# A change to a kernel

A Trainium2 kernel in Tile. Each change is traced through the code before it is run; then its result is given, and at the end why.

## The kernel

This version passes the check below. Parts that the changes do not touch are left out, as marked.

~~~python
import math
from contextlib import ExitStack
import concourse.bass as bass
import concourse.tile as tile
from concourse import bass_isa, mybir
# ... lines 6 to 11 stand in the diff
AX = mybir.AxisListType
PSUM = bass.MemoryType.PSUM
DRAM = bass.MemoryType.DRAM
P = 125
D = 256
EPS = 1e-5
BIG = 1e30
class Ctx:
    def __init__(self, tc, n, e, cpool):
        self.tc, self.nc, self.N, self.E = tc, tc.nc, n, e
        self.NT = n // P
        assert self.NT * P == n
        self.groups = [(g, min(4, self.NT - g)) for g in range(0, self.NT, 4)]
        self.T = -(-e // 1024) * 8
        nc = self.nc
        self.ident = cpool.tile([128, 128], F32, name="ident")
        make_identity(nc, self.ident)
        self.ones_row = cpool.tile([1, 128], F32, name="ones_row")
        nc.vector.memset(self.ones_row, 1.0)
        self.ones_col = cpool.tile([128, 1], F32, name="ones_col")
        nc.vector.memset(self.ones_col, 1.0)
        self.eps = cpool.tile([128, 1], F32, name="eps")
        nc.vector.memset(self.eps, EPS)
        self.bd = cpool.tile([128, 128], F32, name="bd")
        nc.vector.memset(self.bd, 0.0)
        for b in range(4):
            nc.vector.memset(self.bd[b * 32 : b * 32 + 32, b * 32 : b * 32 + 32], 1.0)
def pools(k, stack, sbuf=(), psum=()):
    out = []
    for name, bufs in sbuf:
        out.append(stack.enter_context(k.tc.tile_pool(name=name, bufs=bufs)))
    for name, bufs in psum:
        out.append(stack.enter_context(k.tc.tile_pool(name=name, bufs=bufs, space=PSUM)))
    return out
def load_w(k, pool, w, name):
    kk, m = w.shape
    t = pool.tile([128, kk // 128, m], F32, name=name, tag=name)
    k.nc.sync.dma_start(t, w.rearrange("(c p) m -> p c m", p=128))
    return t
def load_col(k, pool, b, name):
    m = b.shape[0]
    t = pool.tile([128, m // 128], F32, name=name, tag=name)
    k.nc.sync.dma_start(t, b.rearrange("(c p) -> p c", p=128))
    return t
def load_row(k, pool, b, name):
    m = b.shape[0]
    t = pool.tile([1, m], F32, name=name, tag=name)
    k.nc.sync.dma_start(t, b.rearrange("(a m) -> a m", a=1))
    return t
def tok(ap):
    return ap.rearrange("(i p) d -> p i d", p=P)
def ln_stats(k, pool, src):
    nc = k.nc
    st = pool.tile([P, k.NT, 6], F32, name="ln_st", tag="ln_st")
# ... lines 66 to 77 left out
def ln_to_T(k, pool, pp, src, dstT, g=None, b=None, keep=None):
    nc = k.nc
    mv, rs = ln_stats(k, pool, src)
    for g0, ng in k.groups:
# ... lines 82 to 88 left out
        for c in range(2):
# ... lines 90 to 94 left out
            dst = dstT[:, c, g0 * P : (g0 + ng) * P]
# ... lines 96 to 101 left out
def row_matmul(k, ps, lhs, w, bias, n_chunks):
    nc = k.nc
    for c in range(n_chunks):
        nc.tensor.matmul(ps, lhs(c), w(c), start=(c == 0), stop=(bias is None and c == n_chunks - 1))
    if bias is not None:
        nc.tensor.matmul(ps, k.ones_row[:, :P], bias, start=False, stop=True)
def mlp(k, hp, pp, xT, w1, b1, w2, b2, func, add):
    nc = k.nc
    nj = w1.shape[2] // 128
    for g0, ng in k.groups:
        cols = slice(g0 * P, (g0 + ng) * P)
        hid = hp.tile([128, nj, 4 * P], F32, name="hid", tag="hid")
        for j in range(nj):
            ps = pp.tile([128, 512], F32, name="mm", tag="mm")
# ... lines 116 to 129 left out
def last_of_equals(k, pp, wp, f, w, a):
    nc = k.nc
    for t0 in range(0, k.T, 4):
        row = pp.tile([128, 512], F32, name="row", tag="row")
        for u in range(4):
            nc.tensor.transpose(
                row[:, u * 128 : u * 128 + 128],
                f[:, t0 + u : t0 + u + 1].to_broadcast([128, 128]), k.ident,
            )
        for u in range(4):
            junk = wp.tile([128, 128], F32, name="junk", tag="junk")
            nc.vector.scalar_tensor_tensor(
                junk, row[:, u * 128 : u * 128 + 128], f[:, t0 + u : t0 + u + 1], w,
                op0=ALU.is_equal, op1=ALU.mult, accum_out=a[:, t0 + u : t0 + u + 1],
            )
def edge_prep(k, dram, keep, src, dst):
    nc, N, T, E = k.nc, k.N, k.T, k.E
    counts = dram.tile([N * N + 128, 1], F32, name="counts")
    idx = dram.tile([128, 4, T], I32, name="idx")
    dstc = dram.tile([128, T], F32, name="dstc")
    full, rem = E // T, E % T
    mult = keep.tile([128, T], F32, name="mult")
    spot = keep.tile([128, T], I32, name="spot")
    with ExitStack() as st:
        p1, wp, pp = pools(k, st, [("edge", 1), ("edge_w", 3)], [("edge_ps", 4)])
        zero = p1.tile([P, N], F32, name="zero")
        nc.gpsimd.memset(zero, 0.0)
        cells = counts[0 : N * N, :].rearrange("(i p s) one -> i p (s one)", i=k.NT, p=P)
        for i in range(k.NT):
            nc.sync.dma_start(cells[i], zero)
        nc.sync.dma_start(counts[N * N : N * N + 128, :].rearrange("s one -> one s"), zero[0:1, :128])
        sd = p1.tile([128, 2, T], I32, name="sd")
        nc.vector.memset(sd, 0)
        for a, arr in enumerate((src, dst)):
            nc.sync.dma_start(sd[:full, a], arr[0 : full * T].rearrange("(p t) -> p t", t=T))
            if rem:
                nc.sync.dma_start(
                    sd[full : full + 1, a, :rem], arr[full * T : E].rearrange("(p t) -> p t", p=1)
                )
        nc.sync.dma_start(idx[:, 0:2, :], sd)
        sf = p1.tile([128, 2, T], F32, name="sf")
        nc.vector.tensor_copy(sf, sd)
        pad = p1.tile([128, T], F32, name="pad")
        nc.gpsimd.iota(
            pad, pattern=[[1, T]], base=0, channel_multiplier=T, allow_small_or_imprecise_dtypes=True
        )
        nc.vector.tensor_scalar(pad, pad, float(E), None, op0=ALU.is_ge)
        own_n = p1.tile([128, 1], F32, name="own_n")
        own_nn = p1.tile([128, 1], F32, name="own_nn")
        nc.gpsimd.iota(
            own_n, pattern=[[0, 1]], base=N, channel_multiplier=1, allow_small_or_imprecise_dtypes=True
        )
        nc.gpsimd.iota(
            own_nn, pattern=[[0, 1]], base=N * N, channel_multiplier=1,
            allow_small_or_imprecise_dtypes=True,
        )
        dm = p1.tile([128, T], F32, name="dm")
        fm = p1.tile([128, T], F32, name="fm")
        nc.vector.scalar_tensor_tensor(fm, sf[:, 1], float(N), sf[:, 0], op0=ALU.mult, op1=ALU.add)
        nc.vector.scalar_tensor_tensor(fm, pad, own_nn, fm, op0=ALU.mult, op1=ALU.add)
        nc.vector.scalar_tensor_tensor(dm, pad, own_n, sf[:, 1], op0=ALU.mult, op1=ALU.add)
        nc.sync.dma_start(dstc, dm)
        w = p1.tile([128, 128], F32, name="w")
        ji = p1.tile([128, 128], I32, name="ji")
        nc.gpsimd.iota(ji, pattern=[[1, 128]], base=0, channel_multiplier=-1)
        nc.vector.tensor_scalar(w, ji, 0.0, 1023.0, op0=ALU.is_gt, op1=ALU.mult)
        nc.vector.tensor_scalar_add(w, w, 1.0)
        def spots(f, own, a, out):
            nc.vector.tensor_scalar(pad, a, 1023.5, None, op0=ALU.is_lt)
            nc.vector.scalar_tensor_tensor(pad, f, own, pad, op0=ALU.subtract, op1=ALU.mult)
            nc.vector.tensor_scalar(out, pad, own, None, op0=ALU.add)
        last_of_equals(k, pp, wp, fm, w, mult)
        spots(fm, own_nn, mult, spot)
        a = p1.tile([128, T], F32, name="a")
        ix = p1.tile([128, 2, T], I32, name="ix")
        last_of_equals(k, pp, wp, dm, w, a)
        spots(dm, own_n, a, ix[:, 0])
        nc.vector.tensor_copy(ix[:, 1], dm)
        nc.sync.dma_start(idx[:, 2:4, :], ix)
    for t in range(T):
        nc.gpsimd.indirect_dma_start(
            out=counts, out_offset=bass.IndirectOffsetOnAxis(ap=spot[:, t : t + 1], axis=0),
# ... lines 212 to 217 stand in the diff
    with ExitStack() as st:
        big, wts, wp, hp, pp, cx = pools(
            k, st, [("m_big", 1), ("m_w", 2), ("m_work", 2), ("m_hid", 2)], [("m_ps", 2), ("m_cx", 1)]
        )
        y = big.tile([P, NT, D], F32, name="y")
        for g0, ng in k.groups:
            nc.sync.dma_start(y[:, g0 : g0 + ng], tok(x)[:, g0 : g0 + ng])
        hT = big.tile([128, 2, N], F32, name="hT")
        kT = big.tile([128, 2, N], F32, name="kT")
        mv, rs = ln_stats(k, wp, y)
        for i in range(NT):
            ln_tile(k, y[:, i], y[:, i], mv, rs, i)
        def add(i, ps):
            nc.vector.tensor_tensor(y[:, i], ps, y[:, i], op=ALU.add)
        for l in range(4):
            g1 = load_col(k, wts, a["ln1_g"][l], "g1")
            e1 = load_col(k, wts, a["ln1_b"][l], "e1")
            wk = load_w(k, wts, a["Wk"][l], "wk")
            wqv = wts.tile([128, 2, 2 * D], F32, name="wqv", tag="wqv")
            nc.sync.dma_start(wqv[:, :, :D], a["Wq"][l].rearrange("(c p) m -> p c m", p=128))
            nc.sync.dma_start(wqv[:, :, D:], a["Wv"][l].rearrange("(c p) m -> p c m", p=128))
            wo = load_w(k, wts, a["Wo"][l], "wo")
            bo = load_row(k, wts, a["bo"][l], "bo")
            g2 = load_col(k, wts, a["ln2_g"][l], "g2")
            e2 = load_col(k, wts, a["ln2_b"][l], "e2")
            w1 = load_w(k, wts, a["W1"][l], "w1")
            b1 = load_col(k, wts, a["b1"][l], "b1")
            w2 = load_w(k, wts, a["W2"][l], "w2")
            b2 = load_row(k, wts, a["b2"][l], "b2")
            ln_to_T(k, wp, pp, y, hT, g1, e1)
            kmx = wp.tile([128, 2], F32, name="kmx", tag="kmx")
            ksum = wp.tile([128, 2], F32, name="ksum", tag="ksum")
            for c in range(2):
                for g0, ng in k.groups:
                    cols = slice(g0 * P, (g0 + ng) * P)
                    ps = pp.tile([128, 512], F32, name="mm", tag="mm")
                    for ci in range(2):
                        nc.tensor.matmul(
                            ps[:, : ng * P], wk[:, ci, c * 128 : c * 128 + 128], hT[:, ci, cols],
                            start=(ci == 0), stop=(ci == 1),
                        )
                    nc.scalar.copy(kT[:, c, cols], ps[:, : ng * P])
                nc.vector.tensor_reduce(kmx[:, c : c + 1], kT[:, c], axis=AX.X, op=ALU.max)
            nc.vector.tensor_scalar_mul(kmx, kmx, -scale)
            for c in range(2):
                nc.scalar.activation(
                    kT[:, c], kT[:, c], AF.Exp, bias=kmx[:, c : c + 1], scale=scale,
                    accum_out=ksum[:, c : c + 1],
                )
            nc.vector.reciprocal(ksum, ksum)
            ctx = [cx.tile([128, 512], F32, name=f"cx{c}", tag=f"cx{c}") for c in range(2)]
            for g0, ng in k.groups:
# ... lines 270 to 273 left out
                for j in range(ng):
                    cols = slice((g0 + j) * P, (g0 + j + 1) * P)
                    ps = pp.tile([128, 512], F32, name="mm", tag="mm")
# ... lines 277 to 303 left out
                for c in range(2):
                    pq = pp.tile([128, 512], F32, name="tp", tag="tp")
# ... lines 306 to 326 left out
        for g0, ng in k.groups:
            nc.sync.dma_start(tok(y_out)[:, g0 : g0 + ng], y[:, g0 : g0 + ng])
def l0_conv(k, hT, counts, a, n):
    nc, N, NT = k.nc, k.N, k.NT
    with ExitStack() as st:
        big, wts = pools(k, st, [("c_big", 1), ("c_w", 1)])
        qT = big.tile([128, 2, N], F32, name="qT")
        kT = big.tile([128, 2, N], F32, name="kT")
        v = big.tile([P, NT, D], F32, name="v")
        ws = load_w(k, wts, a[f"w{n}s"], "ws")
        bs = load_col(k, wts, a[f"b{n}s"], "bs")
        gam = load_col(k, wts, a[f"g{n}"], "gam")
        bet = load_col(k, wts, a[f"be{n}"], "bet")
        with ExitStack() as s2:
# ... lines 341 to 348 left out
            for g0, ng in k.groups:
                cols = slice(g0 * P, (g0 + ng) * P)
                for c in range(2):
                    for w, dst in ((wq, qT), (wk, kT)):
                        ps = pp.tile([128, 512], F32, name="mm", tag="mm")
# ... lines 354 to 358 left out
                        if w is wq:
                            nc.scalar.activation(
                                dst[:, c, cols], ps[:, : ng * P], AF.Identity,
                                bias=bq[:, c : c + 1], scale=0.125,
# ... lines 363 to 375 left out
        with ExitStack() as s2:
            cp, mp, pm, ptp, wp, ps_s, ps_t, ps_o = pools(
# ... lines 378 to 381 left out
            cells = counts[0 : N * N, :].rearrange("(i p s) one -> i p (s one)", i=NT, p=P)
            gpairs = [k.groups[i : i + 2] for i in range(0, len(k.groups), 2)]
            flat = 0
            for i in range(NT):
                blk = slice(i * P, i * P + P)
                cnt = cp.tile([P, N], F32, name="cnt", tag="cnt")
# ... lines 388 to 391 left out
                for m in range(2):
# ... lines 393 to 398 left out
                    for hh in range(2):
                        rows = slice(hh * 64, hh * 64 + 64)
# ... lines 401 to 403 left out
                        for gi, pair in enumerate(gpairs):
                            s = ps_s.tile([P, 2, 512], F32, name="s", tag="s")
                            for b, (g0, ng) in enumerate(pair):
                                nc.tensor.matmul(
                                    s[:, b, : ng * P], qT[rows, m, blk],
                                    kT[rows, m, g0 * P : (g0 + ng) * P], start=True, stop=True,
                                )
                            same = len(pair) == 2 and pair[0][1] == pair[1][1]
                            for b, (g0, ng) in enumerate(pair):
                                if same and b:
                                    continue
                                nb = 2 if same else 1
                                cols = slice(g0 * P, (g0 + nb * ng) * P)
                                at = gi * 2 + b
                                nc.vector.tensor_tensor_reduce(
                                    out=p[:, cols].rearrange("p (b c) -> p b c", b=nb),
                                    in0=s[:, b : b + nb, : ng * P],
                                    in1=msk[:, cols].rearrange("p (b c) -> p b c", b=nb),
                                    scale=1.0, scalar=-3e38, op0=ALU.add, op1=ALU.max,
                                    accum_out=mx[:, at : at + 1],
# ... lines 424 to 427 left out
                        nc.vector.tensor_reduce(nm, mx[:, : len(k.groups)], axis=AX.X, op=ALU.max)
                        nc.vector.tensor_scalar_mul(nm, nm, -1.0)
                        nc.scalar.activation(p, p, AF.Exp, bias=nm, scale=1.0)
                        den = wp.tile([P, 1], F32, name="den", tag="den")
                        nc.vector.scalar_tensor_tensor(
                            p, p, 1.0, cnt, op0=ALU.mult, op1=ALU.mult, accum_out=den
                        )
                        nc.vector.tensor_scalar_max(den, den, 1e-30)
                        nc.vector.reciprocal(den, den)
                        dg = wp.tile([P, P], F32, name="dg", tag="dg")
                        nc.vector.tensor_scalar_mul(dg, k.ident[:P, :P], den)
                        for g0, ng in k.groups:
                            pt = ps_t.tile([P, 512], F32, name="pt", tag="pt")
                            for j in range(ng):
                                nc.tensor.matmul(
                                    pt[:, j * P : j * P + P], p[:, (g0 + j) * P : (g0 + j + 1) * P],
                                    dg, start=True, stop=True,
                                )
                            pts = ptp.tile([P, 4 * P], F32, name="pts", tag="pts")
                            flat += 1
                            if flat % 3 == 0:
                                nc.vector.tensor_copy(pts[:, : ng * P], pt[:, : ng * P])
                            else:
                                nc.scalar.copy(pts[:, : ng * P], pt[:, : ng * P])
                            for j in range(ng):
                                nc.tensor.matmul(
                                    o[rows, :P], v[:, g0 + j, h * 64 : h * 64 + 64],
                                    pts[:, j * P : j * P + P], start=False,
                                    stop=(g0 + j == NT - 1), skip_group_check=True,
                                )
                    nc.scalar.activation(
# ... lines 459 to 482 stand in the diff
        hT = big.tile([128, 2, k.N], F32, name="hT")
        with ExitStack() as s2:
            wp, pp = pools(k, s2, [("g_w", 2)], [("g_ps", 2)])
# ... lines 486 to 493 stand in the diff
                ym = wp.tile([P, 4, D], F32, name="ym", tag="ym")
                nc.sync.dma_start(ym[:, :ng], tok(y_mix)[:, g0 : g0 + ng])
                for j in range(ng):
                    i = g0 + j
                    ps = pp.tile([128, 512], F32, name="tp", tag="tp")
                    for c in range(2):
                        nc.tensor.transpose(
                            ps[:P, c * 128 : c * 128 + 128], hT[:, c, i * P : i * P + P], k.ident
                        )
                    nc.vector.tensor_tensor(xcur[:, i], ps[:P, :D], xcur[:, i], op=ALU.add)
                    nc.gpsimd.tensor_tensor(xcur[:, i], xcur[:, i], ym[:, j], op=ALU.add)
def l0_ffn(k, xcur, a):
    nc, N, NT = k.nc, k.N, k.NT
    NE = 16
    with ExitStack() as st:
        big, one, wts, wp, hp, pp = pools(
            k, st, [("f_big", 1), ("f_one", 1), ("f_w", 2), ("f_wk", 2), ("f_hid", 2)], [("f_ps", 2)]
        )
        acc = big.tile([P, NT, D], F32, name="acc")
        xT = big.tile([128, 2, N], F32, name="xT")
        ln_to_T(k, wp, pp, xcur, xT, keep=acc)
        gw = load_w(k, one, a["gate_w"], "gw")
        gb = load_row(k, one, a["gate_b"], "gb")
        b2 = one.tile([NE, D], F32, name="b2")
        nc.sync.dma_start(b2, a["b2"])
        b1 = one.tile([128, NE, 4], F32, name="b1")
        nc.sync.dma_start(b1, a["b1"].rearrange("e (c p) -> p e c", p=128))
        lg = one.tile([P, NT, NE], F32, name="lg")
        for i in range(NT):
            ps = pp.tile([128, 512], F32, name="o", tag="o")
            row_matmul(
# ... lines 525 to 528 left out
        nc.gpsimd.iota(
            io, pattern=[[1, NE]], base=-64, channel_multiplier=0, allow_small_or_imprecise_dtypes=True
        )
        iob = io.unsqueeze(1).to_broadcast([P, NT, NE])
# ... lines 533 to 535 left out
        for r in range(2):
            nc.vector.tensor_reduce(mx[r], lg, axis=AX.X, op=ALU.max)
            nc.vector.tensor_tensor(
                oh[r], lg, mx[r].unsqueeze(2).to_broadcast([P, NT, NE]), op=ALU.is_equal
            )
            nc.vector.tensor_tensor(oh[r], oh[r], iob, op=ALU.mult)
            nc.vector.tensor_reduce(at, oh[r], axis=AX.X, op=ALU.min)
            nc.vector.tensor_tensor(
                oh[r], iob, at.unsqueeze(2).to_broadcast([P, NT, NE]), op=ALU.is_equal
            )
            if r == 0:
                nc.vector.scalar_tensor_tensor(lg, oh[0], -BIG, lg, op0=ALU.mult, op1=ALU.add)
# ... lines 548 to 574 left out
        gam = one.tile([P, D], F32, name="gam")
        nc.sync.dma_start(gam, a["gamma"].partition_broadcast(P))
        bet = one.tile([P, D], F32, name="bet")
# ... lines 578 to 584 left out
def segment_max(k, dram, idx_s, idx_d, dstc, alpha):
    nc, tc, N, T = k.nc, k.tc, k.N, k.T
    amax = dram.tile([N + 128, 8], F32, name="amax")
    with ExitStack() as st:
        one, wp, pp = pools(k, st, [("s_one", 1), ("s_wk", 2)], [("s_ps", 2)])
# ... lines 590 to 622 left out
                    junk = wp.tile([128, 128], F32, name="junk", tag="junk")
# ... lines 624 to 644 left out
    nc, tc, N, NT, T, E = k.nc, k.tc, k.N, k.NT, k.T, k.E
# ... lines 646 to 652 left out
        (one,) = pools(k, st, [("e_one", 1)])
        ix = one.tile([128, 4, T], I32, name="ix")
        nc.sync.dma_start(ix, idx)
        dstc = one.tile([128, T], F32, name="dstc")
# ... lines 657 to 662 left out
            zero = pw.tile([P, NT, D + 8], F32, name="zero")
# ... lines 664 to 678 left out
                sq = wp.tile([P, 4, D], F32, name="sq", tag="sq")
# ... lines 680 to 683 left out
                        ps = pp.tile([128, 512], F32, name="mm", tag="mm")
# ... lines 685 to 696 left out
        full = E // T
# ... lines 698 to 763 left out
        nc.gpsimd.partition_all_reduce(gx, gm, channels=128, reduce_op=bass_isa.ReduceOp.max)
# ... lines 765 to 768 left out
        nc.vector.tensor_reduce(low, alpha, axis=AX.X, op=ALU.min)
        nc.vector.tensor_scalar(low, low, -50.0 / inv, None, op0=ALU.is_lt)
        flag = one.tile([128, 1], F32, name="flag")
        nc.gpsimd.partition_all_reduce(flag, low, channels=128, reduce_op=bass_isa.ReduceOp.max)
        fi = one.tile([128, 1], I32, name="fi")
        nc.vector.tensor_copy(fi, flag)
        cond = nc.values_load(fi[0:1, 0:1], min_val=0, max_val=1)
        with tc.If(cond > 0):
            segment_max(k, dram, ix[:, 2], ix[:, 3], dstc, alpha)
        nc.scalar.activation(alpha, alpha, AF.Exp, scale=inv)
# ... lines 779 to 788 left out
                eq = wp.tile([128, 4, 128], F32, name="eq", tag="eq")
# ... lines 790 to 803 left out
                    ps = pp.tile([128, 512], F32, name="mm", tag="mm")
# ... lines 805 to 832 left out
    sq = wp.tile([P, 8, 32], F32, name="un_sq", tag="un_sq")
# ... lines 834 to 848 left out
def l1_mix(k, xT, xcur, a):
    nc, NT, N = k.nc, k.NT, k.N
    s = 32.0 ** 0.25
    W = 11 * 33
    with ExitStack() as st:
        one, wp = pools(k, st, [("q_one", 1), ("q_wk", 2)])
# ... lines 855 to 876 left out
                    ps = pp.tile([128, 2, 128], F32, name="mm", tag="mm")
# ... lines 878 to 919 left out
        with ExitStack() as s2:
            op, pp, pq = pools(k, s2, [("q_op2", 2)], [("q_ps2", 2), ("q_psq", 2)])
            for i in range(NT):
                tokc = slice(i * P, i * P + P)
                ps = pp.tile([128, 512], F32, name="mm", tag="mm")
# ... lines 925 to 933 left out
                tp = pp.tile([128, 512], F32, name="mm", tag="mm")
# ... lines 935 to 939 left out
                qT = wp.tile([128, 2, P], F32, name="qT", tag="qT")
                nc.scalar.copy(qT.rearrange("p c n -> p (c n)"), tp[:, : 2 * P])
                y = wp.tile([P, 8, 33], F32, name="y", tag="y")
                lin = pp.tile([128, 512], F32, name="mm", tag="mm")
# ... lines 944 to 954 left out
                for h in range(8):
                    c, hh = h // 4, h % 4
                    rows = slice(hh * 32, hh * 32 + 32)
                    r = pq.tile([P, 3, 512], F32, name="r", tag="r")
                    for b in range(3):
                        nc.tensor.matmul(
                            r[:, b, :W], qT[rows, c], m2[c][rows, b], start=True, stop=True,
                            tile_position=(hh * 32, 0),
# ... lines 963 to 981 left out
                tp = pp.tile([128, 512], F32, name="mm", tag="mm")
# ... lines 983 to 989 left out
                po = pp.tile([128, 512], F32, name="mm", tag="mm")
                row_matmul(k, po[:P, :D], lambda ci: zT[:, ci], lambda ci: wpr[:, ci, :], bpr, 2)
                nc.vector.tensor_tensor(xcur[:, i], po[:P, :D], xcur[:, i], op=ALU.add)
def l1_ffn(k, dram, xcur, a, out):
    nc, NT, N = k.nc, k.NT, k.N
# ... lines 995 to 997 left out
    with ExitStack() as st:
        big, one, wp, hp, pp = pools(
            k, st, [("d_big", 1), ("d_one", 1), ("d_wk", 2), ("d_hid", 2)], [("d_ps", 2)]
        )
        xl = big.tile([P, NT, D], F32, name="xl")
        xT = big.tile([128, 2, N], F32, name="xT")
        w1 = load_w(k, one, a["w1"], "w1")
        w2 = load_w(k, one, a["w2"], "w2")
        b1 = load_col(k, one, a["b1"], "b1")
        b2 = load_row(k, one, a["b2"], "b2")
        wr = load_w(k, one, a["wr"], "wr")
        br = load_row(k, one, a["br"], "br")
        ln_to_T(k, wp, pp, xcur, xT, keep=xl)
        for i in range(NT):
            nc.gpsimd.tensor_tensor(xcur[:, i], xcur[:, i], xl[:, i], op=ALU.add)
        row = one.tile([1, N], F32, name="row")
        for g0, ng in k.groups:
            cols = slice(g0 * P, (g0 + ng) * P)
            ps = pp.tile([128, 512], F32, name="tp", tag="tp")
            for c in range(2):
                nc.tensor.matmul(
                    ps[0:1, : ng * P], wr[:, c, :], xT[:, c, cols], start=(c == 0), stop=(c == 1)
                )
            nc.vector.tensor_scalar(row[:, cols], ps[0:1, : ng * P], br, None, op0=ALU.add)
# ... lines 1022 to 1026 left out
        before = one.tile([P, P], F32, name="before")
        ji = one.tile([P, P], I32, name="ji")
        nc.gpsimd.iota(ji, pattern=[[1, P]], base=0, channel_multiplier=-1)
        nc.vector.tensor_scalar(before, ji, 0.0, None, op0=ALU.is_lt)
        cnt = one.tile([P, NT, 4], F32, name="cnt")
        nc.vector.memset(cnt, 0.0)
        junk = one.tile([P, N], F32, name="junk")
        ones = one.tile([P, N], F32, name="ones")
        nc.gpsimd.memset(ones, 1.0)
        for i in range(NT):
            wi = w[:, i : i + 1]
            spans = [(0, i * P, ALU.is_ge, ones), (i * P, N, ALU.is_gt, ones)]
            for b, (lo, hi, op, m) in enumerate(spans):
                if lo < hi:
                    nc.vector.scalar_tensor_tensor(
                        junk[:, lo:hi], all_w[:, lo:hi], wi, m[:, lo:hi], op0=op, op1=ALU.mult,
                        accum_out=cnt[:, i, b : b + 1],
                    )
            dgs = slice(i * P, i * P + P)
            nc.vector.scalar_tensor_tensor(
                junk[:, dgs], all_w[:, dgs], wi, before, op0=ALU.is_equal, op1=ALU.mult,
                accum_out=cnt[:, i, 2:3],
            )
        rank = one.tile([P, NT], F32, name="rank")
        nc.vector.tensor_reduce(rank, cnt, axis=AX.X, op=ALU.add)
        nc.vector.scalar_tensor_tensor(w, rank, kk - 0.5, w, op0=ALU.is_lt, op1=ALU.mult)
        def add(i, ps):
            nc.vector.scalar_tensor_tensor(
                xcur[:, i], ps, w[:, i : i + 1], xcur[:, i], op0=ALU.mult, op1=ALU.add
# ... lines 1056 to 1080 stand in the diff
        with ExitStack() as s2:
            (big,) = pools(k, s2, [("l1_xT", 1)])
            xT = big.tile([128, 2, n], F32, name="xT1")
            with ExitStack() as s3:
                wp, pp = pools(k, s3, [("l1_w", 2)], [("l1_ps", 2)])
                ln_to_T(k, wp, pp, xcur, xT)
            l1_gnn(k, dram, xT, xcur, idx, dstc, a["edge_attr_64"], sub("L1_gnn_"))
            show("g1", xcur)
# ... lines 1089 to 1094 stand in the diff
def kernel(**inputs):
    import numpy as _np
    import concourse.bacc as _bacc
    import concourse.tile as _tile
    from concourse import mybir as _mybir
    from concourse.bass_utils import run_bass_kernel_spmd as _run
    nc = _bacc.Bacc("TRN2", target_bir_lowering=False, num_devices=1)
    arrays, args = {}, {}
    for name, a in inputs.items():
        if name in _SKIP:
            continue
        if name.startswith("L1_") and name.split("_", 2)[2] in _TURN:
            a = _np.transpose(a)
        a = _np.ascontiguousarray(a)
        arrays[f"in_{name}_dram"] = a
        args[name] = nc.dram_tensor(f"in_{name}_dram", a.shape, _mybir.dt.from_np(a.dtype), kind="ExternalInput").ap()
    outs = []
    for i, (shape, dtype) in enumerate(_OUTS):
        dt = _mybir.dt.from_np(_np.dtype(dtype))
        outs.append(nc.dram_tensor(f"out_{i}_dram", shape, dt, kind="ExternalOutput").ap())
    with _tile.TileContext(nc) as tc:
        gps_kernel(tc, args, *outs)
# ... lines 1117 to 1119 left out
~~~

## The check

Each version is built for the chip and then run in the instruction-level simulator with its race detector on. The run must end, and the outputs must be finite and agree with the reference within bounds. A version can fail by a data race, a semaphore race, a deadlock, NaN or inf, wrong values, a read of memory that it has not written, or a refusal by the build. The simulator fills memory that was never written with NaN and refuses most reads of bytes that still belong to an earlier tile. Tile gives a tile its slot at its first write; tiles of one tag take their slots in the order in which the code first writes them, while other ready work may be reordered; a deadlock over slots is found when the kernel is built. The race detector takes semaphore waits and drains, with what follows from them, as order. Queue order serves between TensorE's matmuls and transposes, except in the row-tile case below; on another engine it does not order a compute instruction's write after an earlier compute instruction's read, whatever the distance. It also counts as data races, when nothing orders them, two engines on one PSUM bank and 32-partition quadrant, reads included; two matmuls from different row tiles of one tiling mode into one bank and quadrant; and two Pool instructions in which different Q7 cores both read or both write the same 16 partitions, the cores being counted from each operand's start partition. A wait on an engine's compute instruction covers its earlier compute instructions. Most reads of SBUF or PSUM bytes last written under another tensor's name are refused, padding included.

## Change 1, to the kernel above

~~~diff
--- before.py
+++ after.py
@@ -6,6 +6,7 @@
 from concourse.bass import ds
 from concourse.masks import make_identity
 F32 = mybir.dt.float32
+BF16 = mybir.dt.bfloat16
 I32 = mybir.dt.int32
 AF = mybir.ActivationFunctionType
 ALU = mybir.AluOpType
@@ -212,6 +213,145 @@
             in_=mult[:, t : t + 1], in_offset=None, compute_op=ALU.add,
         )
     return counts, idx, dstc
+def split_rows(lo, hi):
+    mid = lo + (hi - lo) // 16 * 16
+    return [(a, b) for a, b in ((lo, mid), (mid, hi)) if a < b]
+def after(k, ins, others):
+    for other in others:
+        k.tc.add_manual_dep(
+            ins.ins, other.ins.name,
+            mybir.DependencyInfo(mybir.DependencyClass.Sync, mybir.DependencyReason.DATA),
+            reason="rows of the table",
+        )
+HALO = 64
+def edge_index(k, dram, src, dst):
+    nc, N, T, E = k.nc, k.N, k.T, k.E
+    idx = dram.tile([128, 4, T], I32, name="idx")
+    dstc = dram.tile([128, T], F32, name="dstc")
+    full, rem = E // T, E % T
+    with ExitStack() as st:
+        p1, wp, pp = pools(k, st, [("edge", 1), ("edge_w", 3)], [("edge_ps", 4)])
+        sd = p1.tile([128, 2, T], I32, name="sd")
+        nc.vector.memset(sd, 0)
+        for a, arr in enumerate((src, dst)):
+            for lo, hi in split_rows(0, full):
+                nc.sync.dma_start(
+                    sd[lo:hi, a], arr[lo * T : hi * T].rearrange("(p t) -> p t", t=T)
+                )
+            if rem:
+                nc.sync.dma_start(
+                    sd[full : full + 1, a, :rem], arr[full * T : E].rearrange("(p t) -> p t", p=1)
+                )
+        nc.sync.dma_start(idx[:, 0:2, :], sd)
+        pad = p1.tile([128, T], F32, name="pad")
+        nc.gpsimd.iota(
+            pad, pattern=[[1, T]], base=0, channel_multiplier=T, allow_small_or_imprecise_dtypes=True
+        )
+        nc.vector.tensor_scalar(pad, pad, float(E), None, op0=ALU.is_ge)
+        own_n = p1.tile([128, 1], F32, name="own_n")
+        nc.gpsimd.iota(
+            own_n, pattern=[[0, 1]], base=N, channel_multiplier=1, allow_small_or_imprecise_dtypes=True
+        )
+        dm = p1.tile([128, T], F32, name="dm")
+        nc.vector.tensor_copy(dm, sd[:, 1])
+        nc.vector.scalar_tensor_tensor(dm, pad, own_n, dm, op0=ALU.mult, op1=ALU.add)
+        nc.sync.dma_start(dstc, dm)
+        w = p1.tile([128, 128], F32, name="w")
+        ji = p1.tile([128, 128], I32, name="ji")
+        nc.gpsimd.iota(ji, pattern=[[1, 128]], base=0, channel_multiplier=-1)
+        nc.vector.tensor_scalar(w, ji, 0.0, 1023.0, op0=ALU.is_gt, op1=ALU.mult)
+        nc.vector.tensor_scalar_add(w, w, 1.0)
+        a = p1.tile([128, T], F32, name="a")
+        ix = p1.tile([128, 2, T], I32, name="ix")
+        last_of_equals(k, pp, wp, dm, w, a)
+        nc.vector.tensor_scalar(pad, a, 1023.5, None, op0=ALU.is_lt)
+        nc.vector.scalar_tensor_tensor(pad, dm, own_n, pad, op0=ALU.subtract, op1=ALU.mult)
+        nc.vector.tensor_scalar(ix[:, 0], pad, own_n, None, op0=ALU.add)
+        nc.vector.tensor_copy(ix[:, 1], dm)
+        nc.sync.dma_start(idx[:, 2:4, :], ix)
+    return idx, dstc
+def pair_counts(k, dram, keep, src, dst, over):
+    nc, tc, N, T, E = k.nc, k.tc, k.N, k.T, k.E
+    W = T + 2 * HALO
+    mid = slice(HALO, HALO + T)
+    counts = dram.tile([N * N + 128 * T, 1], F32, name="counts_t")
+    full, rem = E // T, E % T
+    mult = keep.tile([128, T], F32, name="mult")
+    spot = keep.tile([128, T], I32, name="spot")
+    with ExitStack() as st:
+        (p1,) = pools(k, st, [("pairs", 1)])
+        zero = p1.tile([P, N], F32, name="zero")
+        nc.gpsimd.memset(zero, 0.0)
+        cells = counts[0 : N * N, :].rearrange("(i p s) one -> i p (s one)", i=k.NT, p=P)
+        fills = [nc.scalar.dma_start(cells[i], zero) for i in range(k.NT)]
+        ed = p1.tile([128, 2, W], I32, name="ed")
+        for j in range(2):
+            nc.gpsimd.iota(ed[:, j], pattern=[[1, W]], base=N, channel_multiplier=0)
+        nc.vector.memset(ed[0:1, :, :HALO], -1)
+        for j, arr in enumerate((src, dst)):
+            rows = arr[0 : full * T].rearrange("(p t) -> p t", t=T)
+            last = arr[full * T : E].rearrange("(p t) -> p t", p=1)
+            for lo, hi in split_rows(0, full):
+                nc.sync.dma_start(ed[lo:hi, j, mid], rows[lo:hi])
+                nc.sync.dma_start(ed[lo + 1 : hi + 1, j, :HALO], rows[lo:hi, T - HALO :])
+            for lo, hi in split_rows(1, full):
+                nc.sync.dma_start(ed[lo - 1 : hi - 1, j, HALO + T :], rows[lo:hi, :HALO])
+            nc.sync.dma_start(ed[full : full + 1, j, HALO : HALO + rem], last)
+            nc.sync.dma_start(ed[full - 1 : full, j, HALO + T :], last[:, :HALO])
+        ef = p1.tile([128, 2, W], F32, name="ef")
+        nc.vector.tensor_copy(ef, ed)
+        s, d = ef[:, 0], ef[:, 1]
+        key = p1.tile([128, W], F32, name="key")
+        nc.vector.scalar_tensor_tensor(key, d, float(N), s, op0=ALU.mult, op1=ALU.add)
+        bad = p1.tile([128, 2, W], F32, name="bad")
+        nc.vector.memset(bad, 0.0)
+        nc.vector.tensor_tensor(bad[:, 0, : W - 1], d[:, : W - 1], d[:, 1:], op=ALU.is_gt)
+        nc.vector.tensor_tensor(
+            bad[:, 1, : W - HALO], d[:, : W - HALO], d[:, HALO:], op=ALU.is_equal
+        )
+        nc.vector.tensor_reduce(over, bad.rearrange("p a w -> p (a w)"), axis=AX.X, op=ALU.max)
+        eq = [p1.tile([128, W], BF16, name=f"eq{b}") for b in range(2)]
+        num = p1.tile([128, 2, T], BF16, name="num")
+        nc.vector.memset(num, 0.0)
+        for h in range(1, HALO + 1):
+            e = eq[h % 2]
+            lo = HALO - h
+            nc.vector.tensor_tensor(
+                e[:, lo : HALO + T], key[:, lo : HALO + T], key[:, HALO : HALO + T + h],
+                op=ALU.is_equal,
+            )
+            nc.vector.tensor_tensor(num[:, 0], num[:, 0], e[:, lo : lo + T], op=ALU.add)
+            nc.vector.tensor_tensor(num[:, 1], num[:, 1], e[:, mid], op=ALU.add)
+        nc.vector.tensor_scalar_add(mult, num[:, 0], 1.0)
+        cell = p1.tile([128, T], F32, name="cell")
+        own = p1.tile([128, T], F32, name="own")
+        last = p1.tile([128, T], F32, name="last")
+        nc.gpsimd.iota(
+            own, pattern=[[1, T]], base=N * N, channel_multiplier=T,
+            allow_small_or_imprecise_dtypes=True,
+        )
+        nc.vector.scalar_tensor_tensor(
+            cell, s[:, mid], float(N), d[:, mid], op0=ALU.mult, op1=ALU.add
+        )
+        nc.vector.tensor_tensor(cell, cell, own, op=ALU.subtract)
+        nc.vector.tensor_scalar(last, num[:, 1], 0.5, None, op0=ALU.is_lt)
+        nc.vector.tensor_tensor(cell, cell, last, op=ALU.mult)
+        nc.vector.tensor_scalar(last, d[:, mid], N - 0.5, None, op0=ALU.is_lt)
+        nc.vector.tensor_tensor(cell, cell, last, op=ALU.mult)
+        nc.vector.tensor_tensor(spot, cell, own, op=ALU.add)
+    done = []
+    for t in range(T):
+        ins = nc.gpsimd.indirect_dma_start(
+            out=counts, out_offset=bass.IndirectOffsetOnAxis(ap=spot[:, t : t + 1], axis=0),
+            in_=mult[:, t : t + 1], in_offset=None,
+        )
+        tc.declare_no_dep(ins.ins, group="cells", reason="cells of their own")
+        tc.add_to_no_dep_group("cells", ins.ins)
+        done.append(ins)
+    sign = keep.tile([1, 1], F32, name="sign")
+    ready = nc.sync.dma_start(sign, counts[0:1, :])
+    after(k, ready, done)
+    return counts, ready
 def l0_mix(k, x, a, y_out):
     nc, N, NT = k.nc, k.N, k.NT
     scale = 32.0 ** -0.25
@@ -459,24 +599,191 @@
                         new[:, m], o[:, :P], AF.Identity, bias=bs[:, m : m + 1], scale=1.0
                     )
                 nc.vector.tensor_copy(hT[:, :, blk], new)
-            for c in range(2):
-                bst = wp.tile([128, NT, 6], F32, name="bst", tag="bst")
-                bmv = wp.tile([128, 2], F32, name="bmv", tag="bmv")
-                sc = wp.tile([128, 1], F32, name="sc", tag="sc")
-                sh = wp.tile([128, 1], F32, name="sh", tag="sh")
-                for i in range(NT):
-                    nc.vector.bn_stats(bst[:, i], hT[:, c, i * P : i * P + P])
-                nc.vector.bn_aggr(bmv, bst)
-                nc.scalar.activation(sc, bmv[:, 1:2], AF.Sqrt, bias=k.eps, scale=1.0)
-                nc.vector.reciprocal(sc, sc)
-                nc.vector.tensor_tensor(sc, sc, gam[:, c : c + 1], op=ALU.mult)
-                nc.vector.tensor_tensor(sh, bmv[:, 0:1], sc, op=ALU.mult)
-                nc.vector.tensor_tensor(sh, bet[:, c : c + 1], sh, op=ALU.subtract)
-                nc.scalar.activation(hT[:, c], hT[:, c], AF.Identity, bias=sh, scale=sc)
-                nc.vector.scalar_tensor_tensor(
-                    hT[:, c], hT[:, c], 0.1, hT[:, c], op0=ALU.mult, op1=ALU.max
-                )
-def l0_gnn(k, x, counts, a, y_mix, xcur):
+            batch_norm(k, wp, hT, gam, bet)
+def l0_conv_t(k, hT, counts, ready, a, n, over):
+    nc, N, NT = k.nc, k.N, k.NT
+    cells = counts[0 : N * N, :].rearrange("(i p d) one -> i p (d one)", i=NT, p=P)
+    with ExitStack() as st:
+        big, wts = pools(k, st, [("c_big", 1), ("c_w", 1)])
+        qT = big.tile([128, 2, N], F32, name="qT")
+        kT = big.tile([128, 2, N], F32, name="kT")
+        v = big.tile([P, NT, D], F32, name="v")
+        ws = load_w(k, wts, a[f"w{n}s"], "ws")
+        bs = load_col(k, wts, a[f"b{n}s"], "bs")
+        gam = load_col(k, wts, a[f"g{n}"], "gam")
+        bet = load_col(k, wts, a[f"be{n}"], "bet")
+        neg = wts.tile([128, 1], F32, name="neg")
+        with ExitStack() as s2:
+            pw, sp, pp = pools(k, s2, [("c_pw", 1), ("c_sq", 3)], [("c_pps", 2)])
+            wq = load_w(k, pw, a[f"w{n}q"], "wq")
+            wk = load_w(k, pw, a[f"w{n}k"], "wk")
+            wv = load_w(k, pw, a[f"w{n}v"], "wv")
+            bq = load_col(k, pw, a[f"b{n}q"], "bq")
+            bk = load_col(k, pw, a[f"b{n}k"], "bk")
+            bv = load_row(k, pw, a[f"b{n}v"], "bv")
+            nc.vector.tensor_scalar_mul(bq, bq, 0.125)
+            halves = pw.tile([128, 128], BF16, name="halves")
+            nc.vector.memset(halves, 0.0)
+            for b in range(2):
+                nc.vector.memset(halves[b * 64 : b * 64 + 64, b * 64 : b * 64 + 64], 1.0)
+            nmax = pw.tile([128, 2, 2, len(k.groups)], F32, name="nmax")
+            for gi, (g0, ng) in enumerate(k.groups):
+                cols = slice(g0 * P, (g0 + ng) * P)
+                w_ = ng * P
+                for c in range(2):
+                    for b, (w, bias, scale, dst) in enumerate(
+                        ((wq, bq, 0.125, qT), (wk, bk, 1.0, kT))
+                    ):
+                        ps = pp.tile([128, 512], F32, name="mm", tag="mm")
+                        for ci in range(2):
+                            nc.tensor.matmul(
+                                ps[:, :w_], w[:, ci, c * 128 : c * 128 + 128], hT[:, ci, cols],
+                                start=(ci == 0), stop=(ci == 1),
+                            )
+                        sq = sp.tile([128, 512], BF16, name="sq", tag="sq")
+                        nc.scalar.activation(
+                            sq[:, :w_], ps[:, :w_], AF.Square, bias=bias[:, c : c + 1], scale=scale
+                        )
+                        nc.vector.tensor_scalar(
+                            dst[:, c, cols], ps[:, :w_], scale, bias[:, c : c + 1],
+                            op0=ALU.mult, op1=ALU.add,
+                        )
+                        ln = pp.tile([128, 512], F32, name="ln", tag="ln")
+                        nc.tensor.matmul(ln[:, :w_], halves, sq[:, :w_], start=True, stop=True)
+                        nc.vector.tensor_reduce(
+                            nmax[:, b, c, gi : gi + 1], ln[:, :w_], axis=AX.X, op=ALU.max
+                        )
+                for j in range(ng):
+                    i = g0 + j
+                    ps = pp.tile([128, 512], F32, name="o", tag="o")
+                    row_matmul(
+                        k, ps[:P, :D], lambda c: hT[:, c, i * P : i * P + P],
+                        lambda c: wv[:, c, :], bv, 2,
+                    )
+                    nc.scalar.copy(v[:, i], ps[:P, :D])
+            n2 = pw.tile([128, 2, 2], F32, name="n2")
+            nc.vector.tensor_reduce(n2, nmax, axis=AX.X, op=ALU.max)
+            nb = pw.tile([128, 2], F32, name="nb")
+            nc.vector.tensor_tensor(nb, n2[:, 0], n2[:, 1], op=ALU.mult)
+            b1 = pw.tile([128, 1], F32, name="b1")
+            nc.vector.tensor_reduce(b1, nb, axis=AX.X, op=ALU.max)
+            ball = pw.tile([128, 1], F32, name="ball")
+            nc.gpsimd.partition_all_reduce(ball, b1, channels=128, reduce_op=bass_isa.ReduceOp.max)
+            nc.scalar.activation(ball, ball, AF.Sqrt, scale=1.04)
+            nc.vector.tensor_scalar_mul(neg, ball, -1.0)
+        with ExitStack() as s2:
+            one, cp, pm, pq, wp, ps_s, ps_o, ps_n = pools(
+                k, s2,
+                [("c_one", 1), ("c_cnt", 4), ("c_p", 3), ("c_pc", 3), ("c_wk", 2)],
+                [("c_ps_s", 2), ("c_ps_o", 1), ("c_ps_n", 1)],
+            )
+            ones = one.tile([P, 32], F32, name="ones")
+            nc.vector.memset(ones, 1.0)
+            pick = one.tile([128, 2, 128], F32, name="pick")
+            nc.vector.memset(pick, 0.0)
+            for h in range(4):
+                nc.vector.memset(
+                    pick[h * 32 : h * 32 + 1, h // 2, h % 2 * 64 : h % 2 * 64 + 64], 1.0
+                )
+            good = one.tile([128, len(k.groups)], F32, name="good")
+            for gi, (g0, ng) in enumerate(k.groups):
+                w_ = ng * P
+                cols = slice(g0 * P, g0 * P + w_)
+                o = [ps_o.tile([128, 512], F32, name=f"o{m}", tag=f"o{m}") for m in range(2)]
+                dn = ps_o.tile([128, 512], F32, name="dn", tag="dn")
+                for j in range(NT):
+                    first, last = j == 0, j == NT - 1
+                    blk = slice(j * P, j * P + P)
+                    cnt = cp.tile([P, 500], F32, name="cnt", tag="cnt")
+                    ld = nc.sync.dma_start(cnt[:, :w_], cells[j, :, cols])
+                    after(k, ld, [ready])
+                    for m in range(2):
+                        s = ps_s.tile([P, 2, 512], F32, name="s", tag="s")
+                        for hh in range(2):
+                            rows = slice(hh * 64, hh * 64 + 64)
+                            nc.tensor.matmul(
+                                s[:, hh, :w_], kT[rows, m, blk], qT[rows, m, cols],
+                                start=True, stop=True,
+                            )
+                        p = pm.tile([P, 2, 500], F32, name="p", tag="p")
+                        nc.scalar.activation(
+                            p[:, :, :w_], s[:, :, :w_], AF.Exp, bias=neg[:P], scale=1.0
+                        )
+                        pc = pq.tile([P, 2, 500], F32, name="pc", tag="pc")
+                        nc.vector.tensor_tensor(
+                            pc[:, :, :w_], p[:, :, :w_],
+                            cnt[:, :w_].unsqueeze(1).to_broadcast([P, 2, w_]), op=ALU.mult,
+                        )
+                        for hh in range(2):
+                            h = 2 * m + hh
+                            nc.tensor.matmul(
+                                o[m][hh * 64 : hh * 64 + 64, :w_], v[:, j, h * 64 : h * 64 + 64],
+                                pc[:, hh, :w_], start=first, stop=last, skip_group_check=True,
+                            )
+                        for hh in range(2):
+                            h = 2 * m + hh
+                            nc.tensor.matmul(
+                                dn[h * 32 : h * 32 + 32, :w_], ones, pc[:, hh, :w_],
+                                start=first, stop=last, skip_group_check=True,
+                                tile_position=(0, h * 32),
+                            )
+                junk = wp.tile([128, 500], F32, name="junk", tag="junk")
+                nc.vector.tensor_scalar(
+                    junk[:, :w_], dn[:, :w_], 1e-20, None, op0=ALU.is_ge, op1=ALU.add,
+                    accum_out=good[:, gi : gi + 1],
+                )
+                rd = wp.tile([128, 500], F32, name="rd", tag="rd")
+                nc.vector.tensor_scalar_max(rd[:, :w_], dn[:, :w_], 1e-30)
+                nc.vector.reciprocal(rd[:, :w_], rd[:, :w_])
+                os = []
+                for m in range(2):
+                    t = wp.tile([128, 500], F32, name=f"os{m}", tag=f"os{m}")
+                    nc.scalar.copy(t[:, :w_], o[m][:, :w_])
+                    os.append(t)
+                sk = []
+                for m in range(2):
+                    ps = ps_n.tile([128, 512], F32, name="n", tag="n")
+                    for c in range(2):
+                        nc.tensor.matmul(
+                            ps[:, :w_], ws[:, c, m * 128 : m * 128 + 128], hT[:, c, cols],
+                            start=(c == 0), stop=(c == 1),
+                        )
+                    t = wp.tile([128, 500], F32, name=f"sk{m}", tag=f"sk{m}")
+                    nc.scalar.activation(
+                        t[:, :w_], ps[:, :w_], AF.Identity, bias=bs[:, m : m + 1], scale=1.0
+                    )
+                    sk.append(t)
+                for m in range(2):
+                    ps = ps_n.tile([128, 512], F32, name="n", tag="n")
+                    nc.tensor.matmul(ps[:, :w_], pick[:, m], rd[:, :w_], start=True, stop=True)
+                    nc.vector.tensor_tensor(os[m][:, :w_], ps[:, :w_], os[m][:, :w_], op=ALU.mult)
+                    nc.vector.tensor_tensor(
+                        hT[:, m, cols], os[m][:, :w_], sk[m][:, :w_], op=ALU.add
+                    )
+            gsum = one.tile([128, 1], F32, name="gsum")
+            nc.vector.tensor_reduce(gsum, good, axis=AX.X, op=ALU.add)
+            nc.vector.tensor_scalar(over, gsum, N - 0.5, None, op0=ALU.is_lt)
+            batch_norm(k, wp, hT, gam, bet)
+def batch_norm(k, wp, hT, gam, bet):
+    nc, NT = k.nc, k.NT
+    for c in range(2):
+        bst = wp.tile([128, NT, 6], F32, name="bst", tag="bst")
+        bmv = wp.tile([128, 2], F32, name="bmv", tag="bmv")
+        sc = wp.tile([128, 1], F32, name="sc", tag="sc")
+        sh = wp.tile([128, 1], F32, name="sh", tag="sh")
+        for i in range(NT):
+            nc.vector.bn_stats(bst[:, i], hT[:, c, i * P : i * P + P])
+        nc.vector.bn_aggr(bmv, bst)
+        nc.scalar.activation(sc, bmv[:, 1:2], AF.Sqrt, bias=k.eps, scale=1.0)
+        nc.vector.reciprocal(sc, sc)
+        nc.vector.tensor_tensor(sc, sc, gam[:, c : c + 1], op=ALU.mult)
+        nc.vector.tensor_tensor(sh, bmv[:, 0:1], sc, op=ALU.mult)
+        nc.vector.tensor_tensor(sh, bet[:, c : c + 1], sh, op=ALU.subtract)
+        nc.scalar.activation(hT[:, c], hT[:, c], AF.Identity, bias=sh, scale=sc)
+        nc.vector.scalar_tensor_tensor(
+            hT[:, c], hT[:, c], 0.1, hT[:, c], op0=ALU.mult, op1=ALU.max
+        )
+def l0_gnn(k, x, conv, y_mix, xcur):
     nc = k.nc
     with ExitStack() as st:
         (big,) = pools(k, st, [("g_hT", 1)])
@@ -486,8 +793,8 @@
             for g0, ng in k.groups:
                 nc.sync.dma_start(xcur[:, g0 : g0 + ng], tok(x)[:, g0 : g0 + ng])
             ln_to_T(k, wp, pp, xcur, hT)
-        l0_conv(k, hT, counts, a, 1)
-        l0_conv(k, hT, counts, a, 2)
+        conv(hT, 1)
+        conv(hT, 2)
         with ExitStack() as s2:
             wp, pp = pools(k, s2, [("g_w2", 2)], [("g_ps2", 2)])
             for g0, ng in k.groups:
@@ -1056,25 +1363,20 @@
             )
             nc.sync.dma_start(tok(out)[:, i], xcur[:, i])
         mlp(k, hp, pp, xT, w1, b1, w2, b2, AF.Gelu_apprx_tanh, add)
-def gps_kernel(tc, a, out, dump=None):
-    n, e = a["x"].shape[0], a["src"].shape[0]
+def network(k, dram, a, out, pairs, dump=None):
     sub = lambda pre: {s[len(pre) :]: v for s, v in a.items() if s.startswith(pre)}
+    tc, n = k.tc, k.N
     with ExitStack() as st:
-        cpool = st.enter_context(tc.tile_pool(name="const", bufs=1))
-        dram = st.enter_context(tc.tile_pool(name="scratch", bufs=1, space=DRAM))
-        k = Ctx(tc, n, e, cpool)
         y_mix = dram.tile([n, D], F32, name="y_mix")
         def show(name, xcur):
             if dump is not None and name in dump:
                 tc.nc.sync.dma_start(tok(dump[name]), xcur)
         with tc.tile_pool(name="spots", bufs=1) as keep:
-            counts, idx, dstc = edge_prep(k, dram, keep, a["src"], a["dst"])
+            idx, dstc, conv = pairs(keep)
             l0_mix(k, a["x"], sub("L0_mix_"), y_mix)
-        if dump is not None and "mix0" in dump:
-            tc.nc.sync.dma_start(dump["mix0"], y_mix)
         xpool = st.enter_context(tc.tile_pool(name="xcur", bufs=1))
         xcur = xpool.tile([P, k.NT, D], F32, name="xcur")
-        l0_gnn(k, a["x"], counts, sub("L0_gnn_"), y_mix, xcur)
+        l0_gnn(k, a["x"], lambda hT, l: conv(hT, l, sub("L0_gnn_")), y_mix, xcur)
         show("x1", xcur)
         l0_ffn(k, xcur, sub("L0_ffn_"))
         show("x2", xcur)
@@ -1089,6 +1391,34 @@
             l1_mix(k, xT, xcur, sub("L1_mix_"))
         show("x3", xcur)
         l1_ffn(k, dram, xcur, sub("L1_ffn_"), out)
+def gps_kernel(tc, a, out, dump=None):
+    n, e = a["x"].shape[0], a["src"].shape[0]
+    nc = tc.nc
+    with ExitStack() as st:
+        cpool = st.enter_context(tc.tile_pool(name="const", bufs=1))
+        k = Ctx(tc, n, e, cpool)
+        over = cpool.tile([128, 3], F32, name="over")
+        with tc.tile_pool(name="scratch", bufs=1, space=DRAM) as dram:
+            def pairs(keep):
+                counts, ready = pair_counts(k, dram, keep, a["src"], a["dst"], over[:, 0:1])
+                idx, dstc = edge_index(k, dram, a["src"], a["dst"])
+                return idx, dstc, lambda hT, l, w: l0_conv_t(
+                    k, hT, counts, ready, w, l, over[:, l : l + 1]
+                )
+            network(k, dram, a, out, pairs, dump)
+        worst = cpool.tile([128, 3], F32, name="worst")
+        nc.gpsimd.partition_all_reduce(worst, over, channels=128, reduce_op=bass_isa.ReduceOp.max)
+        top = cpool.tile([128, 1], F32, name="top")
+        nc.vector.tensor_reduce(top, worst, axis=AX.X, op=ALU.max)
+        flag = cpool.tile([128, 1], I32, name="flag")
+        nc.vector.tensor_copy(flag, top)
+        cond = nc.values_load(flag[0:1, 0:1], min_val=0, max_val=1)
+        with tc.If(cond > 0):
+            with tc.tile_pool(name="scratch_g", bufs=1, space=DRAM) as dram:
+                def general(keep):
+                    counts, idx, dstc = edge_prep(k, dram, keep, a["src"], a["dst"])
+                    return idx, dstc, lambda hT, l, w: l0_conv(k, hT, counts, w, l)
+                network(k, dram, a, out, general)
 _SKIP = ["L1_ffn_attention_mask"]
 _TURN = ["We", "Wq", "Wk", "Wv", "Wskip", "Wqkv", "Wproj"]
 _OUTS = [((3125, 256), "float32")]
~~~

### Trace

1. Hunks in order.
- `BF16` is defined.
- `split_rows`, `after`, `edge_index` and `pair_counts` are new. They bring DRAM `counts_t`, `idx`, `dstc`, SBUF `ed`, `key`, `num`, `mult`, `spot`, `sign`, T indirect scatters in the no-dependency group "cells", and `ready`.
- The batch norm moves into `batch_norm`. `l0_conv_t` is new, with PSUM tags `mm`, `ln`, `o`, then `s`, `o0`, `o1`, `dn`, `n`.
- `l0_gnn` calls `conv(hT, 1)` and `conv(hT, 2)`.
- `network` is the old body, with `pairs(keep)`.
- `gps_kernel` runs the fast network, reduces `over`, and reruns the old path under `tc.If`.

2. Sizes. The output is 3125 × 256, so N = 3125 and NT = 25. The groups are six of 4 and one of 1, so `w_` is 500 six times, then 125. E is not printed, so T, `full` and `rem` stay symbols. `last[:, :HALO]` needs `rem >= 64`, and `ed[full : full + 1]` needs `full <= 127`. With rem > 0 the second follows from T·128 ≥ E. N·N = 9,765,625, and adding 128·T stays below 2^24 = 16,777,216, so `cell`, `own` and `key` are exact in fp32.

3. PSUM banks. First phase: `c_pps` has 3 tags × 2 bufs = 6 banks. Second phase: `s` is [125, 2, 512] fp32, 2 banks × 2 bufs = 4. `o0`, `o1` and `dn` take 3, and `n` takes 1. The total is 8 of 8, which fits because the first phase's stack is closed.

4. SBUF per partition in `l0_conv_t`. `xcur` 25,600, `hT` 25,000, `qT` 25,000, `kT` 25,000, `v` 25,600: 126,200 bytes. Second phase: `cnt` 4 × 2,000, `p` and `pc` 6 × 4,000, `c_wk` six tags × 2 × 2,000 plus `bst`: about 58,000. The sum is near 190,000, more than 5 KiB under the ≈208 KiB usable.

5. Do the two score matmuls collide in a bank? `kT[rows, m, blk]` starts at partition 0 for hh = 0 and 64 for hh = 1, so these are different row tiles. They write `s[:, 0, :w_]` and `s[:, 1, :w_]`, 2 KiB apart, hence different banks. On reuse, a slot's hh bank receives the same row tile again, after the Exp read. Closed by the shape `[P, 2, 512]`.

6. Do open accumulation groups clear each other? The Trainium skill, "PSUM — Partial Sum Buffer", states that a first matmul clears the written-bits of its bank only on the quadrants it writes. `o[m][0:64]` covers quadrants 0–1 and `o[m][64:128]` covers 2–3. `dn[h*32 : h*32+32]` is one quadrant per head, and `tile_position=(0, h * 32)` matches its start partition. At j = 0 each group clears only its own quadrants, and j = 1..24 accumulate. All operands here start at partition 0, one row tile.

7. Two engines on one bank? `ps` in the first phase is read by the ScalarE Square and the VectorE `tensor_scalar`. Both read one tile, and Tile serialises same-bank accesses of two engines within a tile. `dn` is read by VectorE alone, `o[m]` by ScalarE alone.

8. Is `hT` overwritten too early? Group gi writes `hT[:, m, cols]` in the last m loop. The skip matmuls read both `hT[:, c, cols]` in the earlier `sk` loop, and `qT`, `kT`, `v` are complete from the first phase. With one `n` slot the order is sk0, sk1, pick0, pick1. Each is released by a reader that needs no later `n` tile, so there is no slot cycle. `pick` rows 0, 32, 64, 96 select head h into columns `h % 2 * 64`, matching `o[m]`'s partitions.

9. Coverage of `ed`. The two iotas write all 128 × 2 × W words first. The memset and the DMAs overwrite parts, tracked on the tile. Padding holds N + column, strictly rising and ≥ N, so it sets neither `bad` flag and `d < N - 0.5` sends it to `own`. In the window loop, h = 1 gives lo = 63: `e[:, 63:64+T]` is written, and `e[:, 63:63+T]` and `e[:, mid]` are read, both inside. For h = 64, lo = 0 and the second operand ends at HALO+T+64 = W. Counts up to 64 are exact in bf16.

10. Are the scattered cells distinct? Only the last edge of equal keys keeps its cell, and all others go to N·N + p·T + t, inside `counts_t`. This needs `dst` sorted with runs of at most 64. The inputs are not printed. If `dst` is unsorted, equal pairs further apart than 64 could scatter to one cell from two unordered DMAs. That is a possible race, dependent on data.

11. Are the zero fills ordered before the scatters? `fills = [nc.scalar.dma_start(cells[i], zero) ...]` writes `counts[0 : N*N]` from the ScalarE queue. The scatters write the same bytes from the GpSimd queue. `fills` is bound and never used again: there is no `after(k, ins, fills)`. Each scatter calls `tc.declare_no_dep(ins.ins, group="cells")` and then `add_to_no_dep_group`. Read by its arguments, this removes edges only towards earlier members of "cells", and the fills never join it. `counts` is a pool tile, so the tracked write-after-write edge from each fill to each scatter stays. The Trainium skill does not say how far the declaration reaches. The printed lines exempt scatters from scatters only.

12. Are the readers ordered after all scatters? The Trainium skill, "DMA: Bandwidth & Descriptors", states that completion is not FIFO per issuing engine. `after(k, ready, done)` adds a Sync edge from `ready` to all T scatters, and `after(k, ld, [ready])` puts every `cnt` load behind it. That chain closes the read side.

13. Release of `spot` and `mult`. `keep` closes after `l0_mix`, and a release depends on all accessors, here the scatters' reads. `sign` is written by `ready` in the same pool. Later tiles in that space wait on the release.

14. `over`. Column 0 is written by the `bad` reduce, columns 1 and 2 by the `gsum` compare, all on 128 partitions, before `partition_all_reduce`. A node with no incoming edge gives `dn` = 0, so `rd` = 1e30 and `os` = 0, which is finite. It also raises the flag, and the old path then rewrites `out`. The exponent is at most about 0, since `ball` bounds |q||k| with a 1.04 margin, so Exp cannot overflow.

15. Operand legality. The `bf16` `halves`·`sq` matmul goes to fp32 PSUM. The memsets start at partitions 0, 32, 64, 96. Each VectorE instruction has at most one PSUM input. The bf16 adds into `num` are elementwise, not reductions. Tile memory reused inside `If` belongs to closed pools.

16. Weighing. No fault is certain on the printed lines. The possible ones rank as follows: a fill–scatter race if the exemption reached beyond the group, a duplicate cell under unsorted `dst`, then a build refusal in the large `If` body. The riskiest new access is the unordered scatter into `counts_t`. It is closed on the write side by the fills staying outside group "cells", and on the read side by `after(k, ready, done)`. The forecast is a pass, held with moderate confidence.

Verdict before the run: it passes the check (chance of passing: 56 in 100).

### Result

The version passed the check.

## Why change 1 passed

A near version produced NaN or inf:

~~~text
NonfiniteError: counts_t_82 has 1 nan elements, 100%
~~~

From that version to this one:

~~~diff
--- before.py
+++ after.py
@@ -350,5 +350,5 @@
         done.append(ins)
     sign = keep.tile([1, 1], F32, name="sign")
-    ready = nc.sync.dma_start(sign, counts[N * N : N * N + 1, :])
+    ready = nc.sync.dma_start(sign, counts[0:1, :])
     after(k, ready, done)
     return counts, ready
~~~

The weak spot was the one word that `ready` reads. `nc.sync.dma_start(sign, counts[0:1, :])` exists only to gather the edges of `after(k, ready, done)`, and no printed line reads `sign`. It is still a read of DRAM.

The rule comes from the check and the message, not from a skill page: memory never written holds NaN in the simulator, and the near run stopped on such a word.

In `pair_counts` the fills cover `cells = counts[0 : N * N, :]` only. The 128·T spare cells above are written only by a scatter whose `spot` falls back to `own`. Cell N·N = 9,765,625 is `own` for partition 0, t = 0, used only when that edge has a later duplicate or is padding.

The near version read `counts[N * N : N * N + 1, :]`. The message reports one NaN element of `counts_t_82`, 100% of the access. It names no instruction, but this DMA's one-word source is the only line that differs between the two versions.

Cell 0 lies in `cells[0]`, which `nc.scalar.dma_start(cells[i], zero)` writes whatever the edges are. The old `edge_prep` zeroes its own tail with `zero[0:1, :128]`; `pair_counts` has no such fill.

On a chip the stale word would likely sit unused in `sign` (not run).

The trace in hindsight. The forecast was right, but the trace missed the risk the near run exposes. Steps 12 and 13 checked the order of `ready` and the release of `sign`, never who writes `counts[0:1, :]`. Step 10 placed the spare cells "inside `counts_t`" without noting they are unfilled. Steps 11 and 12 decided the forecast.

Step 14 is false in "a 1.04 margin": `scale=1.04` acts under the Sqrt, so the margin on |q||k| is about 1.02. Step 9 is false for one part of the padding: `nc.vector.memset(ed[0:1, :, :HALO], -1)` leaves partition 0's left halo at -1, not N + column; that sets no flag either. Step 2's bound N·N + 128·T covers `own` and the `cell` and keys of real edges, but not the padding's `cell` and `key`, which grow by N + 1 per column.

Step 11 guessed the reach of `declare_no_dep`; steps 2 and 10 rested on unprinted E and inputs. The pass settles the build doubts and shows no race for these inputs in the simulator. It does not show whether the `tc.If` fallback ran.

To carry over. When a change adds a dummy DMA only to carry dependencies, check that the word it reads lies in a range written on every input, not in a spare region that an indirect scatter fills depending on the data.
